# A change to a kernel

A Trainium2 kernel in Tile. Each change is traced through the code before it is run; then its result is given, and at the end why.

## The inputs

From the reference program:

~~~python
kernel_name = 'mk_prb_d2_jaxref_r8_4517a7'
~~~

The reference program's inputs, by name, type and shape:

~~~text
L0_attn_h: float32 [16, 256, 128]
L0_attn_Wqvk: float32 [128, 384]
L0_attn_Wo: float32 [128, 128]
L0_ffn_router_w: float32 [8, 128]
L0_ffn_router_b: float32 [8]
L0_ffn_W: float32 [8, 128, 256]
L0_ffn_V: float32 [8, 128, 256]
L0_ffn_W_out: float32 [8, 256, 128]
L1_attn_Wq: float32 [8, 16, 16]
L1_attn_Wk: float32 [8, 16, 16]
L1_attn_Wv: float32 [8, 16, 16]
L1_attn_W1: float32 [128, 128]
L1_attn_W2: float32 [128, 128]
L1_attn_gn_w: float32 [128]
L1_attn_gn_b: float32 [128]
L1_ffn_Wr: float32 [128, 8]
L1_ffn_br: float32 [8]
L1_ffn_W1: float32 [8, 128, 512]
L1_ffn_b1: float32 [8, 512]
L1_ffn_W2: float32 [8, 512, 128]
L1_ffn_b2: float32 [8, 128]
~~~

## The kernel

This version passes the check below. Parts that the changes do not touch are left out, as marked.

~~~python
import math
from contextlib import ExitStack
from functools import partial
import numpy as np
import concourse.bass as bass
import concourse.tile as tile
from concourse import mybir
from concourse.masks import make_identity
from concourse._compat import with_exitstack
F32 = mybir.dt.float32
BF16 = mybir.dt.bfloat16
I32 = mybir.dt.int32
# ... lines 13 to 17 left out
P = 128
# ... lines 19 to 21 left out
E = 8
CAP = 256
NCH = CAP // 128
DH = 256
H1 = 8
FF = 512
NFC = FF // P
FEW = 512
NFEW = FEW // P
# ... lines 31 to 57 left out
):
    nc = tc.nc
    B, S, D = h.shape
    N = B * S
    NT = N // P
    NBLK = NT // 4
    assert S == 2 * P and D == P
    x_dram = h.rearrange("b s d -> (b s) d").rearrange("(t p) d -> p t d", p=P)
    o_dram = out.rearrange("b s d -> (b s) d").rearrange("(t p) d -> p t d", p=P)
    const = ctx.enter_context(tc.tile_pool(name="const", bufs=1))
    xpool = ctx.enter_context(tc.tile_pool(name="xpool", bufs=1))
    w1pool = ctx.enter_context(tc.tile_pool(name="w1pool", bufs=1))
    dram = ctx.enter_context(tc.tile_pool(name="dram", bufs=1, space=DRAM))
    def bc(ap, shape):
        return ap.to_broadcast(list(shape))
# ... lines 73 to 78 left out
    ident = const.tile([P, P], F32)
# ... lines 80 to 84 left out
    before = const.tile([P, P], F32)
# ... lines 86 to 106 left out
    slots = const.tile([P, FEW], F32)
    nc.gpsimd.iota(slots, pattern=[[1, FEW]], base=0, channel_multiplier=0, allow_small_or_imprecise_dtypes=True)
# ... lines 109 to 119 left out
    carry = const.tile([P, E, NT], F32)
    nc.vector.memset(carry, 1.0)
    nc.vector.memset(carry[:, :, 0:1], 0.0)
    WR = D + E
    xtab = dram.tile([N + FEW, WR], F32)
    ytab = dram.tile([N + CAP, D], F32)
    acc = dram.tile([N + FEW, D], F32)
    big = ctx.enter_context(tc.tile_pool(name="big", bufs=1))
    wk = ctx.enter_context(tc.tile_pool(name="wk", bufs=2))
    ps = ctx.enter_context(tc.tile_pool(name="ps", bufs=8, space=PSUM))
    def bank(shape, name="sc"):
        return ps.tile(shape, F32, tag="sc", name=name)
    chain = {"on": False}
    class InOrder:
        def __init__(self, engine):
            self.engine = engine
            self.last = None
        def __getattr__(self, name):
            f = getattr(self.engine, name)
            def issue(*args, **kw):
                ins = f(*args, **kw)
                if chain["on"] and self.last is not None:
                    tc.add_manual_dep(
                        ins.ins,
                        self.last.name,
# ... lines 145 to 147 left out
                self.last = ins.ins if chain["on"] else None
                return ins
            return issue
    pe, dve, act, pool, sp = (InOrder(e) for e in (nc.tensor, nc.vector, nc.scalar, nc.gpsimd, nc.sync))
    def matmul(*args, **kw):
        return pe.matmul(*args, **kw)
    def transpose(*args):
        return pe.transpose(*args)
    def tt(o, a, b, op, eng=None):
        (eng or dve).tensor_tensor(o, a, b, op)
    xnw = big.tile([P, NT, WR], F32, tag="xnw")
    xnT = big.tile([P, N], F32)
    def ln_stats(mv, t, k):
        st = wk.tile([P, 6], F32, tag="lnst", bufs=4, name="st")
        dve.bn_stats(st, x[:, t, :])
        dve.bn_aggr(mv[:, k, :], st)
    def rsqrt_of(o, var):
# ... lines 165 to 168 left out
        pool.tensor_scalar(o.bitcast(I32), v.bitcast(I32), -0.5, 1597463007.0, ALU.mult, ALU.add)
        for _ in range(3):
            tt(z, o, o, ALU.mult, pool)
            tt(z, z, v, ALU.mult, pool)
            pool.tensor_scalar(z, z, -0.5, 1.5, ALU.mult, ALU.add)
            tt(o, o, z, ALU.mult, pool)
    def normalize(o, t, mv, rstd, k):
        dve.tensor_scalar(o, x[:, t, :], mv[:, k, 0:1], rstd[:, k : k + 1], ALU.subtract, ALU.mult)
    mv0 = big.tile([P, NT, 2], F32)
    rstd0 = big.tile([P, NT], F32)
    def transpose0(i):
        pT = bank([P, 4, P], "pT")
        for k in range(4):
            transpose(pT[:, k, :], xnw[:, 4 * i + k, 0:D], ident)
        act.copy(xnT[:, 512 * i : 512 * i + 512], pT.rearrange("p k n -> p (k n)"))
    def inverse0(i):
        ts = slice(4 * i, 4 * i + 4)
        rsqrt_of(rstd0[:, ts], mv0[:, ts, 1])
    def normalize0(i, ks):
        for t in range(4 * i + ks[0], 4 * i + ks[-1] + 1):
            normalize(xnw[:, t, 0:D], t, mv0, rstd0, t)
# ... lines 190 to 192 left out
    dve.tensor_reduce(r32, ident.rearrange("p (j r) -> p r j", j=4), AX.X, ALU.add)
# ... lines 194 to 196 left out
    dve.tensor_scalar(qm, km, 1.0 / math.sqrt(D), None, ALU.mult)
    kone = r32[:, 16:17]
    spread = w1pool.tile([H0, H0, 8], F32)
    dve.tensor_copy(spread, bc(ident[0:H0, 0:H0].unsqueeze(2), [H0, H0, 8]))
# ... lines 201 to 207 left out
    for n, c0 in ((0, 0), (1, 2 * D)):
# ... lines 209 to 212 left out
            )
    wo_sb = w1pool.tile([P, D], F32)
    for s in range(2):
        for a in range(2):
            for j in range(4):
                r, hd = 64 * s + 32 * a + 8 * j, 8 * (8 * s + 2 * j + a)
                sp.dma_start(wo_sb[r : r + 8, :], Wo[hd : hd + 8, :])
    rw_sb = w1pool.tile([E, D], F32)
    sp.dma_start(rw_sb, router_w)
    rb_sb = w1pool.tile([P, E], F32)
    sp.dma_start(rb_sb, router_b.partition_broadcast(P))
    zeros = big.tile([P, NFEW, WR], F32)
    pool.memset(zeros, 0.0)
    sp.dma_start(xtab[N : N + FEW, :].rearrange("(p r) d -> p r d", p=P), zeros)
    WV_sb = big.tile([P, 2, E, DH], F32, tag="WV")
    Wout_sb = big.tile([P, E, DH // P, D], F32)
    def zero(table, q):
        part = table[q * N // 8 : (q + 1) * N // 8, :].rearrange("(p r) d -> p r d", p=P)
        sp.dma_start(part, zeros[:, :, 0:D])
    def loads0():
        for e in range(0, E, 4):
            es = slice(e, e + 4)
            for k, src in ((0, W), (1, V)):
                for c in range(2):
                    e2 = slice(e + 2 * c, e + 2 * c + 2)
                    sp.dma_start(WV_sb[:, k, e2], src[e2].rearrange("e d f -> d e f"))
                    yield
            for c in range(2):
                e2 = slice(e + 2 * c, e + 2 * c + 2)
                sp.dma_start(Wout_sb[:, e2], W_out[e2].rearrange("e (c p) d -> p e c d", p=P))
                yield
# ... lines 244 to 247 left out
    for i, wsrc in enumerate((Wq, Wk, Wv)):
        sp.dma_start(wst[:, i, :], wsrc.rearrange("h d e -> (h d) e"))
    rW1_sb = w1pool.tile([P, D], F32)
    sp.dma_start(rW1_sb, rW1)
    rW2_sb = w1pool.tile([P, D], F32)
    sp.dma_start(rW2_sb, rW2)
    gnw_sb = w1pool.tile([P, 1], F32)
    sp.dma_start(gnw_sb, gn_w.unsqueeze(1))
    gnb_sb = w1pool.tile([P, 1], F32)
    sp.dma_start(gnb_sb, gn_b.unsqueeze(1))
    wr_sb = w1pool.tile([P, E], F32)
    sp.dma_start(wr_sb, Wr)
    br_sb = w1pool.tile([P, E], F32)
    sp.dma_start(br_sb, br.partition_broadcast(P))
    b1_sb = w1pool.tile([E * NFC, P], F32)
    sp.dma_start(b1_sb, fb1.rearrange("e (c p) -> (e c) p", p=P))
    b2_sb = w1pool.tile([E, D], F32)
    sp.dma_start(b2_sb, fb2)
# ... lines 266 to 268 left out
    def project(n):
        cols = slice(S * n, S * n + S)
        kU = wk.tile([P, 2, S], F32, tag="kU", name="kU")
        qM = wk.tile([P, 2, 2, S], F32, tag="qM", name="qM")
        pq = bank([P, 2, S], "pq")
        pk = bank([P, 2, S], "pk")
        for m, o in ((0, pq), (1, pk)):
            for s in range(2):
                matmul(o[:, s, :], lhsT=wqk[:, m, s, :], rhs=xnT[:, cols], start=True, stop=True)
        for a in range(2):
            act.activation(qM[:, :, a, :], pq, AF.Copy, scale=qm[:, a : a + 1])
        dve.tensor_scalar(kU, pk, kone, None, ALU.add)
        return kU, qM, vas[n % 3]
    def project_v(n):
        pv = bank([P, 2, P], "pv")
        for t in range(2):
            matmul(
                pv[:, t, :],
                lhsT=xnT[:, S * n + t * P : S * n + t * P + P],
                rhs=wqvk_sb[:, D : 2 * D],
# ... lines 289 to 293 left out
    def top(ops, u, js, nm):
        kU, qM, _ = ops
        banks = {j: bank([P, 512], "top") for j in js}
        todo = {j: [] for j in js}
        for j in js:
            r = slice(32 * j, 32 * j + 32)
            if u == 0:
                matmul(banks[j], lhsT=ident_bf, rhs=cmask.rearrange("p j k -> p (j k)"), start=True, stop=True)
                out = banks[j].rearrange("p (s a k) -> p s a k", s=2, a=2)
                for s in range(2):
                    for a in range(2):
                        todo[j].append((out[:, s, a], qM[r, s, a, 0:P], kU[r, s, 0:P], False, P))
            else:
# ... lines 307 to 309 left out
                for a in range(2):
                    todo[j].append((out[:, a], qM[r, s, a, P:S], kU[r, s, :], False, S))
        def after():
            for j in js:
                if u == 0:
                    o = nm[:, 0].rearrange("p (h j) -> p h j", j=4)[:, :, j]
                    i = banks[j].rearrange("p (a k) -> p a k", k=P)
                else:
                    o = nm[:, 1].rearrange("p (h j) -> p h j", j=4)[:, 2 * u - 2 : 2 * u, j]
                    i = banks[j].rearrange("p (a k) -> p a k", a=2)
                dve.tensor_reduce(o, i, AX.X, ALU.max, negate=True)
        return todo, after
    def top_rows(ops, nm):
        qM = ops[1]
        pm = bank([16, S], "pm")
        for c in range(2):
            transpose(pm[:, c * P : c * P + P], nm[:, c, :], ident)
        mT = wk.tile([16, S], F32, tag="mT", name="mT")
        dve.tensor_copy(mT, pm)
        for s in range(2):
            for a in range(2):
                h0 = 8 * s + 4 * a
                sp.dma_start(qM[16:P:32, s, a, :], mT[h0 : h0 + 4, :])
    def weights(ops, u, js, pts):
        kU, qM, _ = ops
        if u not in pts:
            pts[u] = wk.tile([P, 4, 512], F32, tag="pt1" if u == 0 else "pt0", bufs=1 if u == 0 else 2, name="pt")
        pt = pts[u]
        banks = {j: bank([P, 512], "wts") for j in js}
        todo = {j: [] for j in js}
        for j in js:
            r = slice(32 * j, 32 * j + 32)
# ... lines 342 to 348 left out
        def after():
            for j in js:
                act.activation(pt[:, j, :], banks[j], AF.Exp)
            diag = pt[:, js[0] : js[0] + 2, :]
            if u == 0:
                diag, m = diag.rearrange("p j (a q) -> p (j a) q", q=P), 8
            else:
                diag, m = diag.rearrange("p j (a q) -> p (j a) q", q=S)[:, :, 0:P], 4
            return pool.affine_select(
                out=diag,
                in_=diag,
                compare_op=ALU.is_ge,
                fill=0.0,
                base=0,
                pattern=[[0, m], [1, P]],
                channel_multiplier=-1,
            )
        return todo, after
    def together(*parts):
        todo = {}
        for t, _ in parts:
# ... lines 370 to 377 left out
    def values(ops, s, pts, num, dd):
# ... lines 379 to 396 left out
        sv = wk.tile([P, 2, S], F32, tag="sv", name="sv")
        act.copy(sv, av)
        sp.dma_start(dd[8 * s : 8 * s + 8, :].rearrange("(a j) q -> j a q", a=2), sv[2:P:32, :, :])
        for a in range(2):
            r = slice(64 * s + 32 * a, 64 * s + 32 * a + 32)
            sp.dma_start(num[r, :], sv[a:P:4, a, :])
    def denominators(dd):
        dc = wk.tile([P, 32], F32, tag="dc", name="dc")
        sp.dma_start(dc, dd.rearrange("r (c q) -> (r c) q", q=32))
        yield
        yield
        dr = wk.tile([P, 32], F32, tag="dr", name="dr")
        dve.reciprocal(dr, dc)
        di = dram.tile([H0, S], F32, tag="di", bufs=3, name="di")
        sp.dma_start(di.rearrange("r (c q) -> (r c) q", q=32), dr)
        yield
        yield
        den = wk.tile([H0, S], F32, tag="den", name="den")
        sp.dma_start(den, di)
        held["den"] = den
        yield
    def divide(num, den):
        pd = bank([P, S], "pd")
        matmul(pd, lhsT=spread.rearrange("r g d -> r (g d)"), rhs=den, start=True, stop=True)
        wv = wk.tile([P, S], F32, tag="wv", name="wv")
        tt(wv, num, pd, ALU.mult)
        return wv
    def project_out(n, wv):
        po = bank([P, 2, P], "po")
        for c in range(2):
            matmul(po[:, c, :], lhsT=wv[:, c * P : c * P + P], rhs=wo_sb, start=True, stop=True)
        t = 2 * n
        tt(x[:, t : t + 2, :], po, x[:, t : t + 2, :], ALU.add)
    idx = big.tile([P, E, NCH], I32)
    idx1 = big.tile([P, E, NFEW], I32)
    def pairwise(v, tie, nt, tags):
        vj = bc(v.unsqueeze(2), [P, nt, E, E])
        vi = bc(v.unsqueeze(3), [P, nt, E, E])
# ... lines 435 to 437 left out
        tt(g, vj, vi, ALU.is_gt)
        tt(q4, vj, vi, ALU.is_equal)
        tt(q, q, bc(tie.rearrange("p i j -> p (i j)").unsqueeze(1), [P, nt, E * E]), ALU.mult)
# ... lines 441 to 443 left out
    dve.tensor_scalar(rev, eid, -1.0, float(E), ALU.mult, ALU.add)
    lg = wk.tile([P, NT, E], F32, tag="xn1", bufs=1, name="lg")
    rwT = w1pool.tile([P, E], F32)
    def logits(i):
        plog = bank([P, 4, E], "plog")
        for k in range(4):
            t = 4 * i + k
            matmul(plog[:, k, :], lhsT=xnT[:, t * P : t * P + P], rhs=rwT, start=True, stop=True)
        tt(lg[:, 4 * i : 4 * i + 4, :], plog, bc(rb_sb.unsqueeze(1), [P, 4, E]), ALU.add)
    def load_router():
        prw = bank([P, 512], "prw")
        transpose(prw[:, 0:E], rw_sb, ident[0:E, 0:E])
        dve.tensor_copy(rwT, prw[:, 0:E])
    def choose():
        ra = wk.tile([P, 4, NT, E], F32, tag="qTm", name="ra")
        pick = ra[:, 0:2]
        eq, rest = ra[:, 2], ra[:, 3]
        val = wk.tile([P, 2, NT], F32, tag="rt", bufs=3, name="val")
        src = lg
        for k in range(2):
            dve.tensor_reduce(val[:, k, :], src, AX.X, ALU.max)
            tt(eq, src, bc(val[:, k, :].unsqueeze(2), [P, NT, E]), ALU.is_equal)
            tt(eq, eq, bc(rev.unsqueeze(1), [P, NT, E]), ALU.mult)
            yield
            at_ = wk.tile([P, NT], F32, tag="rt", bufs=3, name="at_")
            dve.tensor_reduce(at_, eq, AX.X, ALU.max)
            tt(pick[:, k], eq, bc(at_.unsqueeze(2), [P, NT, E]), ALU.is_equal)
            if k == 0:
                dve.scalar_tensor_tensor(rest, pick[:, 0], -3.0e38, lg, ALU.mult, ALU.add)
                src = rest
            yield
        asg = wk.tile([P, E, NT], F32, tag="qs", name="asg")
        tt(asg.rearrange("p e t -> p t e"), pick[:, 0], pick[:, 1], ALU.add)
        ed = wk.tile([P, NT], F32, tag="rt", bufs=3, name="ed")
        tt(ed, val[:, 1, :], val[:, 0, :], ALU.subtract)
        act.activation(ed, ed, AF.Exp)
        yield
        w0 = wk.tile([P, NT], F32, tag="rt", bufs=3, name="w0")
        dve.tensor_scalar(w0, ed, 1.0, None, ALU.add)
        dve.reciprocal(w0, w0)
        tt(ed, ed, w0, ALU.mult)
        for k, w in ((0, w0), (1, ed)):
            tt(pick[:, k], pick[:, k], bc(w.unsqueeze(2), [P, NT, E]), ALU.mult)
        yield
        tt(xnw[:, :, D : D + E], pick[:, 0], pick[:, 1], ALU.add)
        table = xtab[0:N, :].rearrange("(t p) d -> p t d", p=P)
        find = search(asg, NCH)
        for q in range(8):
            ts = slice(4 * q, 4 * q + 4)
# ... lines 493 to 499 stand in the diff
        matmul(pcnt[:, 1, :], lhsT=ones, rhs=asg_f, start=True, stop=True)
        tot = wk.tile([P, E * NT], F32, tag="qs", name="tot")
        dve.tensor_copy(tot, pcnt[:, 1, :])
        come = wk.tile([P, E * NT], F32, tag="sq", name="come")
        tt(come, pcnt[:, 0, :], asg_f, ALU.add)
        run = wk.tile([P, E, NT], F32, tag="s", name="run")
        run_f = run.rearrange("p e t -> p (e t)")
        dve.tensor_tensor_scan(run_f, carry.rearrange("p e t -> p (e t)"), tot, 0.0, ALU.mult, ALU.add)
        yield
        tt(tot, run_f, tot, ALU.subtract, pool)
        tt(come, come, tot, ALU.add, pool)
        slot_no = bc(slotc[:, 0:nch].unsqueeze(1), [P, E, nch])
        void = wk.tile([P, E, nch], F32, tag="void", bufs=1, name="void")
        tt(void, slot_no, bc(run[:, :, NT - 1 : NT], [P, E, nch]), ALU.is_ge)
        row = wk.tile([P, nch], F32, tag="row", bufs=1, name="row")
        dve.tensor_scalar(row, slotc[:, 0:nch], float(N - (P - 1)), None, ALU.add)
        tt(void, void, bc(row.unsqueeze(1), [P, E, nch]), ALU.mult)
        held["run"] = run
        yield
        yield
        pcT = bank([P, 512], "pcT")
        for h in range(2):
            transpose(pcT[:, h * P : h * P + P], come[:, h * P : h * P + P], ident)
            matmul(
                pcT[:, 2 * P + h : 2 * P + h + 1],
                lhsT=tot[0:1, h * P : h * P + P],
                rhs=ones[0:1, 0:1],
                start=True,
                stop=True,
                skip_group_check=True,
            )
        by = wk.tile([P, 2, P], F32, tag="sq", name="by")
        dve.tensor_copy(by, pcT[:, 0 : 2 * P].rearrange("p (h k) -> p h k", h=2))
        lim = wk.tile([P, 4], F32, tag="lim", bufs=1, name="lim")
        dve.tensor_copy(lim[:, 0:2], pcT[:, 2 * P : 2 * P + 2])
        tag, slot = "kT" if nch == NCH else "qTm", slots[:, 0 : nch * P]
        within = wk.tile([P, 2, nch * P], F32, tag=tag, name="within")
# ... lines 537 to 545 stand in the diff
        held["search"] = within, by, void
        yield
        yield
    def search_expert(e, nch=NCH, idx=idx):
        within, by, void = held["search"]
        pw = bank([P, nch, P], "pw")
        r = slice(32 * (e % 4), 32 * (e % 4) + 32)
        for c in range(nch):
            matmul(
                pw[:, c, :],
                lhsT=within[r, e // 4, c * P : c * P + P],
                rhs=by[r, e // 4, :],
                start=True,
                stop=True,
            )
        leq = wk.tile([P, nch, P - 1], BF16, tag="gp" if nch > NCH else "pw_g", bufs=1 if nch > NCH else 2, name="leq")
        tt(leq, pw[:, :, 0 : P - 1], bc(slotc[:, 0:nch].unsqueeze(2), [P, nch, P - 1]), ALU.is_le)
        o = wk.tile([P, nch], F32, tag="slot", name="slot")
        dve.tensor_reduce(o, leq, AX.X, ALU.add)
        tt(o, o, pw[:, :, P - 1], ALU.add)
        tt(o, o, void[:, e, :], ALU.add, pool)
# ... lines 567 to 572 stand in the diff
        xk = held["xk"][:, e % 3]
        for c in range(NCH):
            pool.indirect_dma_start(
                out=xk[:, c, :],
                out_offset=None,
                in_=xtab,
                in_offset=bass.IndirectOffsetOnAxis(ap=idx[:, e, c : c + 1], axis=0),
            )
        held[e] = [xk]
    def expert_a(e):
        xk = held[e][0]
        pxs = bank([P, CAP], "pxs")
        for c in range(NCH):
            transpose(pxs[:, c * P : c * P + P], xk[:, c, 0:D], ident)
        xsT = wk.tile([P, CAP], F32, tag="sq", name="xsT")
        act.copy(xsT, pxs)
        held[e] = [xk, xsT]
    def expert_b(e):
        xsT = held[e].pop()
        pb = bank([P, 2, CAP], "pb")
        pa = bank([P, 2, CAP], "pa")
# ... lines 594 to 597 left out
        act.activation(sb, pb, AF.Tanh, scale=0.5)
        hT = wk.tile([P, 2, CAP], F32, tag="s", name="ehT")
        dve.scalar_tensor_tensor(sb, sb, 1.0, pb, ALU.add, ALU.mult)
        dve.scalar_tensor_tensor(hT, sb, 0.5, pa, ALU.mult, ALU.mult)
        held[e].append(hT)
    def expert_c(e):
        xk, hT = held.pop(e)
        py = bank([P, 2, D], "py")
        for c in range(2):
            for f in range(2):
                matmul(
                    py[:, c, :],
                    lhsT=hT[:, f, c * P : c * P + P],
                    rhs=Wout_sb[:, e, f, :],
# ... lines 612 to 614 left out
        ys = wk.tile([P, 2, D], F32, tag="rg", name="ys")
        for c in range(2):
            act.activation(ys[:, c, :], py[:, c, :], AF.Copy, scale=xk[:, c, D + e : D + e + 1])
        held[e] = ys
    def scatter(e, c):
        pool.indirect_dma_start(
            out=ytab,
            out_offset=bass.IndirectOffsetOnAxis(ap=idx[:, e, c : c + 1], axis=0),
            in_=held[e][:, c, :],
            in_offset=None,
            compute_op=ALU.add,
        )
    def experts():
        steps = [search_expert, gather, None, expert_a, expert_b, expert_c]
        steps += [partial(scatter, c=c) for c in range(NCH)]
        for portion in range(2 * E + len(steps) - 2):
            for k in reversed(range(len(steps))):
                e, odd = divmod(portion - k, 2)
# ... lines 633 to 635 left out
    def combine(i):
        pool.dma_start(
            out=x[:, 4 * i : 4 * i + 4, :],
            in_=ytab[512 * i : 512 * i + 512, :].rearrange("(t p) d -> p t d", p=P),
            accum_op=ALU.add,
        )
        yield
    lin = np.linspace(np.log(1.0 / 512.0), np.log(1.0 / 32.0), H1)
# ... lines 644 to 647 left out
    kdec = w1pool.tile([P, H1], F32)
    wqk1 = w1pool.tile([P, 2, H1, 16], F32)
    wtok = w1pool.tile([P, 2 * D + E], F32)
    avg = w1pool.tile([P, H1], F32)
    b1T = w1pool.tile([P, E * NFC], F32)
    vms = [w1pool.tile([P, 2, 4, 4, 16], F32, name=f"vm{k}") for k in range(3)]
    prob = big.tile([P, NT, E], F32)
    gate = big.tile([P, NT, E], F32)
    retd = [dram.tile([P, 512], F32, name=f"retd{i}") for i in range(NBLK)]
    gstd = [dram.tile([H1, 512], F32, name=f"gstd{i}") for i in range(NBLK)]
    def prepare1():
        lrow = w1pool.tile([P, H1], F32)
        for hd in range(H1):
            pool.memset(lrow[:, hd : hd + 1], lng[hd])
# ... lines 662 to 666 left out
        act.activation(kdec, lrow, AF.Exp, scale=back)
        lmine = w1pool.tile([P, H1], F32)
        tt(lmine, lrow, blk16, ALU.mult)
        lcol = w1pool.tile([P, 2], F32)
        dve.tensor_reduce(lcol[:, 0:1], lmine, AX.X, ALU.add)
        dve.tensor_scalar(lcol[:, 1:2], lcol[:, 0:1], -1.0, None, ALU.mult)
        yield
        act.activation(qpow, ahead, AF.Exp, scale=lcol[:, 0:1])
        act.activation(kpow, ahead, AF.Exp, scale=lcol[:, 1:2])
        vmean = w1pool.tile([P, 1], F32)
        dve.tensor_reduce(vmean, wst[:, 2, :], AX.X, ALU.add)
        dve.tensor_scalar(vmean, vmean, 1.0 / 16.0, None, ALU.mult)
        dve.tensor_scalar(wst[:, 2, :], wst[:, 2, :], vmean, None, ALU.subtract)
        yield
        for o, i in ((wqk1[:, 0], 0), (wqk1[:, 1], 1), (wtok[:, 0:D], 2), (wtok[:, D + E : 2 * D + E], 1)):
# ... lines 682 to 704 left out
    def transpose1(i, xn1):
        pT = bank([P, 4, P], "pT")
# ... lines 707 to 709 left out
    def retention_in(i):
        cols = slice(512 * i, 512 * i + 512)
        pq = bank([P, 512], "pq1")
        matmul(pq, lhsT=wqk1[:, 0].rearrange("p h e -> p (h e)"), rhs=xnT[:, cols], start=True, stop=True)
        qTm = wk.tile([P, 2, 512], F32, tag="qTm", name="qTm")
# ... lines 715 to 721 left out
    def scores1(n, ops1, s, gs):
        qTm, kT = ops1
# ... lines 724 to 732 left out
        pool.affine_select(
# ... lines 734 to 736 left out
            fill=0.0,
# ... lines 738 to 768 left out
    def retained(n, ops1, s, tok, rg):
        qTm, _ = ops1
        vm, st = tok
        pret = bank([P, S], "pret")
        for t in range(2):
            for a in range(2):
                for j in range(4):
                    matmul(
# ... lines 777 to 781 left out
                        skip_group_check=True,
                    )
        c = slice((n % 2) * S + P, (n % 2) * S + S)
        for a in range(2):
            matmul(
                pret[:, P:S],
                lhsT=st.rearrange("p h d -> p (h d)"),
                rhs=qTm[:, a, c],
                start=False,
                stop=True,
                skip_group_check=True,
            )
        half = rg[:, (n % 2) * S : (n % 2) * S + S]
        tt(
            half.rearrange("p (c n) -> p c n", c=2),
            pret.rearrange("p (c n) -> p c n", c=2),
            bc(qpow.unsqueeze(1), [P, 2, P]),
            ALU.mult,
# ... lines 800 to 803 left out
    def variance(n, sq, pvar):
        matmul(pvar[:, (n % 2) * S : (n % 2) * S + S], lhsT=avg, rhs=sq, start=True, stop=True)
    def group_std(i, rg, pvar):
        sp.dma_start(retd[i], rg)
        v8 = wk.tile([H1, 512], F32, tag="v8", bufs=1, name="v8")
        act.copy(v8, pvar)
        dv = dram.tile([H1, 512], F32, tag="dv", bufs=2, name="dv")
        sp.dma_start(dv, v8)
        yield
        yield
        vc = wk.tile([P, 32], F32, tag="vc", name="vc")
        sp.dma_start(vc, dv.rearrange("r (c q) -> (r c) q", q=32))
        yield
        yield
        vr = wk.tile([P, 32], F32, tag="vr", name="vr")
        rsqrt_of(vr, vc)
        sp.dma_start(gstd[i].rearrange("r (c q) -> (r c) q", q=32), vr)
        yield
    def gates(i):
        p = prob[:, 4 * i : 4 * i + 4, :]
        red = wk.tile([P, 4], F32, tag="red", name="red")
        dve.tensor_reduce(red, p, AX.X, ALU.max)
        tt(p, p, bc(red.unsqueeze(2), [P, 4, E]), ALU.subtract)
        act.activation(p, p, AF.Exp)
        yield
        dve.tensor_reduce(red, p, AX.X, ALU.add)
        dve.reciprocal(red, red)
        tt(p, p, bc(red.unsqueeze(2), [P, 4, E]), ALU.mult)
        g = pairwise(p, lower_eq, 4, ("pw_g", "pw_q"))
        yield
        cnt = wk.tile([P, 4, E], F32, tag="cnt", name="cnt")
        gp = wk.tile([P, 4, E, E], F32, tag="gp", bufs=1, name="gp")
        tt(gp, g, bc(p.unsqueeze(2), [P, 4, E, E]), ALU.mult, pool)
        dve.tensor_reduce(cnt, g, AX.X, ALU.add)
        dve.tensor_scalar(cnt, cnt, 1.5, None, ALU.is_lt)
        yield
        cum = wk.tile([P, 4, E], F32, tag="cum", name="cum")
        dve.tensor_reduce(cum, gp, AX.X, ALU.add)
        dve.tensor_scalar(cum, cum, TOP_P, None, ALU.is_lt)
        tt(cum, cum, cnt, ALU.max)
        tt(gate[:, 4 * i : 4 * i + 4, :], p, cum, ALU.mult)
        rows = xtab[512 * i : 512 * i + 512, :].rearrange("(t p) d -> p t d", p=P)
        sp.dma_start(rows[:, :, D:WR], gate[:, 4 * i : 4 * i + 4, :])
        yield
    def layer1(i):
# ... lines 849 to 857 left out
        xn1 = wk.tile([P, 4, D], F32, tag="xn1", bufs=1, name="xn1")
# ... lines 859 to 861 left out
        rows = xtab[512 * i : 512 * i + 512, :].rearrange("(t p) d -> p t d", p=P)
        sp.dma_start(rows[:, :, 0:D], xn1)
# ... lines 864 to 867 left out
        rg = wk.tile([P, 512], F32, tag="rg", name="rg")
# ... lines 869 to 877 left out
        tok1 = tokens(2 * i + 1)
        scores1(2 * i + 1, ops1, s1, (0, 1))
        yield
        tok1 = state(tok1)
        scores1(2 * i + 1, ops1, s1, (2, 3))
        yield
        sq0 = retained(2 * i, ops1, s0, tok0, rg)
        yield
        pvar = bank([H1, 512], "pvar")
        sq1 = retained(2 * i + 1, ops1, s1, tok1, rg)
        yield
# ... lines 889 to 895 stand in the diff
        done.add(i)
    def norms0():
        for i in range(2, NBLK + 4):
            for half in range(2):
                if i < NBLK:
                    for t in (4 * i + 2 * half, 4 * i + 2 * half + 1):
                        ln_stats(mv0, t, t)
                    if half == 1:
                        inverse0(i)
                if 2 <= i - 2 < NBLK:
                    normalize0(i - 2, (2 * half, 2 * half + 1))
                if half == 0 and 2 <= i - 3 < NBLK:
                    transpose0(i - 3)
                if half == 1 and 2 <= i - 3 < NBLK:
# ... lines 910 to 915 left out
    def load1():
        for q in range(E):
            sp.dma_start(fW1_sb[:, q, :], fW1[q])
            yield
            sp.dma_start(fW2_sb[:, q, :, :], fW2[q].rearrange("(c p) d -> p c d", p=P))
            yield
            zero(acc, q)
            yield
    NF = 8
    def after(portion, *gens):
        return [portion, [g for g in gens]]
    beside = [after(0, loads0()), after(0, norms0(), choose(), experts()), after(22, prepare1())]
# ... lines 928 to 934 stand in the diff
                try:
                    next(gens[0])
                    break
# ... lines 938 to 943 stand in the diff
        ops[n] = project(n)
        project_v(n)
    maxima[0] = wk.tile([P, 2, 16], F32, tag="nm", name="nm")
    for u in range(3):
        together(top(ops[0], u, (0, 1), maxima[0]), top(ops[0], u, (2, 3), maxima[0]))
    top_rows(ops[0], maxima[0])
    chain["on"] = True
    prev = None
    fW1_sb = fW2_sb = None
    for n in range(B):
        pts = {}
        num = wk.tile([P, S], F32, tag="num", name="num")
        dd = dram.tile([H0, S], F32, tag="dd", bufs=3, name="dd")
        if n + 1 < B:
            maxima[n + 1] = wk.tile([P, 2, 16], F32, tag="nm", name="nm")
        sums = denominators(prev[1]) if prev is not None else iter(())
        for u in range(3):
            for js, others in (((0, 1), (2, 3)), ((2, 3), (0, 1))):
                parts = [weights(ops[n], u, others, pts)]
                if n + 1 < B:
                    parts.insert(0, top(ops[n + 1], u, js, maxima[n + 1]))
                together(*parts)
# ... lines 966 to 972 stand in the diff
            top_rows(ops[n + 1], maxima[n + 1])
        if n + 2 < B:
            project_v(n + 2)
        values(ops[n], 0, pts, num, dd)
        if prev is not None:
            wv = divide(prev[0], held["den"])
        values(ops[n], 1, pts, num, dd)
        fill()
        if prev is not None:
            project_out(n - 1, wv)
        prev = num, dd
        fill()
        if n == 8:
# ... lines 986 to 1128 stand in the diff
                for i in range(NBLK):
                    add_gathered(i)
            for i in range(NBLK):
                dense(i, e)
# ... lines 1133 to 1145 stand in the diff
    "L0_attn_Wo",
    "L0_ffn_router_w",
    "L0_ffn_router_b",
    "L0_ffn_W",
    "L0_ffn_V",
    "L0_ffn_W_out",
    "L1_attn_Wq",
    "L1_attn_Wk",
    "L1_attn_Wv",
    "L1_attn_W1",
    "L1_attn_W2",
    "L1_attn_gn_w",
# ... lines 1158 to 1166 left out
def kernel(**inputs):
    import concourse.bacc as _bacc
    from concourse.bass_utils import run_bass_kernel_spmd as _run
    nc = _bacc.Bacc("TRN2", target_bir_lowering=False, num_devices=1)
    arrays, args = {}, []
    for name in _INS:
        a = np.ascontiguousarray(inputs[name])
        arrays[f"in_{name}_dram"] = a
        args.append(
            nc.dram_tensor(f"in_{name}_dram", a.shape, mybir.dt.from_np(a.dtype), kind="ExternalInput").ap()
        )
    for i, (shape, dtype) in enumerate(_OUTS):
        dt = mybir.dt.from_np(np.dtype(dtype))
        args.append(nc.dram_tensor(f"out_{i}_dram", shape, dt, kind="ExternalOutput").ap())
# ... lines 1181 to 1185 left out
~~~

## The check

Each version is built for the chip and then run in the instruction-level simulator with its race detector on. The run must end, and the outputs must be finite and agree with the reference within bounds. A version can fail by a data race, a semaphore race, a deadlock, NaN or inf, wrong values, a read of memory that it has not written, or a refusal by the build. The simulator fills memory that was never written with NaN and refuses most reads of bytes that still belong to an earlier tile. Tile gives a tile its slot at its first write; tiles of one tag take their slots in the order in which the code first writes them, while other ready work may be reordered; a deadlock over slots is found when the kernel is built.

## Change 1, to the kernel above

~~~diff
--- before.py
+++ after.py
@@ -493,7 +493,7 @@
             sp.dma_start(table[:, ts, :], xnw[:, ts, :])
             next(find, None)
             yield
-    def search(asg, nch):
+    def search(asg, nch, both=False):
         pcnt = bank([P, 2, E * NT], "pcnt")
         asg_f = asg.rearrange("p e t -> p (e t)")
         matmul(pcnt[:, 0, :], lhsT=before, rhs=asg_f, start=True, stop=True)
@@ -537,9 +537,10 @@
         pool.tensor_copy(lim[:, 2:4], by[:, :, P - 1])
         past = wk.tile([P, 2, nch * P], F32, tag=tag, name="past")
         for h in range(2):
-            pool.tensor_scalar(within[:, h, :], slot, lim[:, h : h + 1], None, ALU.is_ge)
-            pool.tensor_scalar(past[:, h, :], slot, lim[:, 2 + h : 3 + h], None, ALU.is_ge)
-        tt(within, within, past, ALU.subtract, pool)
+            eng = dve if both and h == 0 else pool
+            eng.tensor_scalar(within[:, h, :], slot, lim[:, h : h + 1], None, ALU.is_ge)
+            eng.tensor_scalar(past[:, h, :], slot, lim[:, 2 + h : 3 + h], None, ALU.is_ge)
+            tt(within[:, h, :], within[:, h, :], past[:, h, :], ALU.subtract, eng)
         yield
         for h in range(2):
             pool.tensor_copy(by[:, h, P - 1 : P], tile0)
@@ -567,6 +568,7 @@
         pool.tensor_copy(idx[:, e, :], o)
     held = {}
     done = set()
+    counts = big.tile([1, E], I32)
     def gather(e):
         if e == 0:
             held["xk"] = wk.tile([P, 3, NCH, WR], F32, tag="qTm", name="xk")
@@ -889,7 +891,10 @@
         variance(2 * i, sq0, pvar)
         variance(2 * i + 1, sq1, pvar)
         yield
-        later = group_std(i, rg, pvar), gates(i)
+        later = [group_std(i, rg, pvar), gates(i)]
+        if i == NBLK - 1:
+            held["later"] = later
+            return
         while later:
             later = [g for g in later if next(g, later) is not later]
             yield
@@ -928,7 +933,7 @@
     starts = [max(58 + 10 * i, (2 * i + 2) * NF + 3) for i in range(NBLK)]
     beside += [after(starts[i], combine(i)) for i in range(NBLK)]
     beside += [after(starts[i] + 4, layer1(i)) for i in range(NBLK - 1)]
-    at = {"portion": 0}
+    at = {"portion": 0, "us": 0.0}
     def fill():
         for start, gens in beside:
             while gens and start <= at["portion"]:
@@ -938,6 +943,173 @@
                 except StopIteration:
                     gens.pop(0)
         at["portion"] += 1
+    loads = {}
+    def load_gating(i):
+        if i == 0:
+            loads["most"] = wk.tile([P, 4, 512], F32, tag="pt1", bufs=1, name="loads")
+        if i % 3 < 2:
+            rb, gs = loads["most"][:, 2 * (i % 3)], loads["most"][:, 2 * (i % 3) + 1]
+        else:
+            rb, gs = (wk.tile([P, 512], F32, tag="gs", bufs=2, name=name) for name in ("rb", "gs"))
+        sp.dma_start(rb, retd[i])
+        sp.dma_start(gs, bc(gstd[i].unsqueeze(1), [H1, 16, 512]))
+        loads[i] = rb, gs
+    def gate_in(i):
+        rb, gs = loads.pop(i)
+        cols = slice(512 * i, 512 * i + 512)
+        pg = bank([P, 512], "pg")
+        matmul(pg, lhsT=rW1_sb, rhs=xnT[:, cols], start=True, stop=True)
+        rT = wk.tile([P, 512], F32, tag="qM", name="rT")
+        dve.scalar_tensor_tensor(rT, rb, gnw_sb, gs, ALU.mult, ALU.mult)
+        dve.tensor_scalar(rT, rT, gnb_sb, None, ALU.add)
+        si = wk.tile([P, 512], F32, tag="kU", name="si")
+        act.activation(si, pg, AF.Tanh, scale=0.5)
+        dve.scalar_tensor_tensor(si, si, 1.0, pg, ALU.add, ALU.mult)
+        dve.scalar_tensor_tensor(rT, si, 0.5, rT, ALU.mult, ALU.add)
+        pgt = bank([E, 4, P], "pgt")
+        for k in range(4):
+            transpose(pgt[:, k, :], gate[:, 4 * i + k, :], ident)
+        gT = wk.tile([E, 4, P], F32, tag="sv", name="gT")
+        act.copy(gT, pgt)
+        loads[i] = rT, gT
+    def gate_out(i):
+        rT, gT = loads.pop(i)
+        xb = x[:, 4 * i : 4 * i + 4, :]
+        po = bank([P, 4, P], "po1")
+        for k in range(4):
+            matmul(
+                po[:, k, :],
+                lhsT=rT[:, k * P : k * P + P],
+                rhs=rW2_sb,
+                start=(k == 0),
+                stop=False,
+                skip_group_check=True,
+            )
+        for k in range(4):
+            matmul(po[:, k, :], lhsT=gT[:, k, :], rhs=b2_sb, start=False, stop=True, skip_group_check=True)
+        tt(xb, po, xb, ALU.add)
+    def expert(e, xT):
+        hT = wk.tile([P, NFC, 512], F32, tag="pt0", name="hT")
+        for f in range(NFC):
+            ph = bank([P, 512], "ph")
+            matmul(ph, lhsT=fW1_sb[:, e, f * P : f * P + P], rhs=xT, start=True, stop=True)
+            bias = b1T[:, e * NFC + f : e * NFC + f + 1]
+            if f % 4 == 3:
+                dve.tensor_scalar(hT[:, f, :], ph, bias, 0.0, ALU.add, ALU.max)
+            else:
+                act.activation(hT[:, f, :], ph, AF.Relu, bias=bias)
+        py = bank([P, 4, P], "py1")
+        for k in range(4):
+            for f in range(NFC):
+                matmul(
+                    py[:, k, :],
+                    lhsT=hT[:, f, k * P : k * P + P],
+                    rhs=fW2_sb[:, e, f, :],
+                    start=(f == 0),
+                    stop=(f == NFC - 1),
+                )
+        return py
+    def dense(i, e):
+        py = expert(e, xnT[:, 512 * i : 512 * i + 512])
+        for k in range(4):
+            t = 4 * i + k
+            dve.scalar_tensor_tensor(
+                x[:, t, :], py[:, k, :], gate[:, t, e : e + 1], x[:, t, :], ALU.mult, ALU.add
+            )
+    xcs = {}
+    def gather1(e):
+        if e % 3 == 0:
+            tag = ("s", "s", "qTm")[e // 3]
+            xcs["of"] = wk.tile([P, 3 if e + 1 < E - 1 else 1, NFEW, WR], F32, tag=tag, name="xc")
+        xc = xcs["of"][:, e % 3]
+        for c in range(NFEW):
+            pool.indirect_dma_start(
+                out=xc[:, c, :],
+                out_offset=None,
+                in_=xtab,
+                in_offset=bass.IndirectOffsetOnAxis(ap=idx1[:, e, c : c + 1], axis=0),
+            )
+        xcs[e] = xc
+    def gathered(e, xc):
+        pT = bank([P, NFEW, P], "pT")
+        for c in range(NFEW):
+            transpose(pT[:, c, :], xc[:, c, 0:D], ident)
+        xcT = wk.tile([P, FEW], F32, tag="kU", name="xcT")
+        act.copy(xcT, pT.rearrange("p k n -> p (k n)"))
+        py = expert(e, xcT)
+        ys = wk.tile([P, NFEW, D], F32, tag="rg", name="ys1")
+        for c in range(NFEW):
+            act.activation(ys[:, c, :], py[:, c, :], AF.Copy, scale=xc[:, c, D + e : D + e + 1])
+            pool.indirect_dma_start(
+                out=acc,
+                out_offset=bass.IndirectOffsetOnAxis(ap=idx1[:, e, c : c + 1], axis=0),
+                in_=ys[:, c, :],
+                in_offset=None,
+                compute_op=ALU.add,
+            )
+    def add_gathered(i):
+        pool.dma_start(
+            out=x[:, 4 * i : 4 * i + 4, :],
+            in_=acc[512 * i : 512 * i + 512, :].rearrange("(t p) d -> p t d", p=P),
+            accum_op=ALU.add,
+        )
+    def store(i):
+        sp.dma_start(o_dram[:, 4 * i : 4 * i + 4, :], x[:, 4 * i : 4 * i + 4, :])
+    def last():
+        for _ in denominators(prev[1]):
+            yield 1.5
+        wv = divide(prev[0], held["den"])
+        yield 1.0
+        project_out(B - 1, wv)
+        for portion, _ in enumerate(layer1(NBLK - 1)):
+            yield 1.5 if portion < 7 else 0.5
+        std, top_p = held["later"]
+        for k, _ in enumerate(top_p):
+            next(std)
+            yield 2.0
+        asg = wk.tile([P, E, NT], F32, tag="qs", name="asg1")
+        dve.tensor_scalar(asg.rearrange("p e t -> p t e"), gate, 0.0, None, ALU.is_gt)
+        next(std, None)
+        yield 1.0
+        for k, _ in enumerate(search(asg, NFEW, both=True)):
+            if "run" in held:
+                dve.tensor_copy(counts, held.pop("run")[0:1, :, NT - 1])
+            if k not in (2, 5):
+                yield (2.0, 1.5, 0.0, 3.5, 0.0)[k]
+            next(std, None)
+        for _ in std:
+            pass
+        done.add(NBLK - 1)
+        for e in range(E - 1):
+            search_expert(e, NFEW, idx1)
+            gather1(e)
+            yield 1.0
+    def turn(us):
+        at["us"] += us
+        while at["us"] > 0 and other:
+            cost, what, i = other[0]
+            if i not in done:
+                at["us"] = 0.0
+                return
+            other.pop(0)
+            what(i)
+            at["us"] -= cost
+    def whole(i):
+        dense(i, E - 1)
+    WHOLE, IN, OUT = 7.4, 1.4, 2.0
+    other = [(WHOLE, whole, i) for i in range(4)]
+    other += [(0.0, load_gating, 0), (0.0, load_gating, 1)]
+    for i in range(NBLK):
+        if i < NBLK - 1:
+            other.append((IN, gate_in, i))
+        if i + 2 < NBLK - 1:
+            other.append((0.0, load_gating, i + 2))
+        if i > 0:
+            other.append((OUT, gate_out, i - 1))
+        if i in (3, 5):
+            other.append((WHOLE, whole, 4 + i // 5))
+    n = NBLK - 1
+    other += [(0.0, load_gating, n), (WHOLE, whole, n - 1), (IN, gate_in, n), (WHOLE, whole, n), (OUT, gate_out, n)]
     ops = {}
     maxima = {}
     for n in range(2):
@@ -966,7 +1138,7 @@
                 next(sums, None)
                 fill()
                 if n + 1 == B:
-                    fill()
+                    turn(4.5)
         if n + 2 < B:
             ops[n + 2] = project(n + 2)
         if n + 1 < B:
@@ -986,143 +1158,14 @@
             fW1_sb = big.tile([P, E, FF], F32, tag="WV", name="fW1_sb")
             fW2_sb = big.tile([P, E, NFC, D], F32, tag="xnw", name="fW2_sb")
             beside.append(after(0, load1()))
-    def gated(i):
-        rb = wk.tile([P, 512], F32, tag="rg", name="rb")
-        sp.dma_start(rb, retd[i])
-        gs = wk.tile([P, 512], F32, tag="gs", bufs=2, name="gs")
-        for hd in range(H1):
-            sp.dma_start(gs[16 * hd : 16 * hd + 16, :], gstd[i][hd].partition_broadcast(16))
-        yield
-        cols = slice(512 * i, 512 * i + 512)
-        xb = x[:, 4 * i : 4 * i + 4, :]
-        pg = bank([P, 512], "pg")
-        matmul(pg, lhsT=rW1_sb, rhs=xnT[:, cols], start=True, stop=True)
-        si = wk.tile([P, 512], F32, tag="kU", name="si")
-        act.activation(si, pg, AF.Tanh, scale=0.5)
-        dve.scalar_tensor_tensor(si, si, 1.0, pg, ALU.add, ALU.mult)
-        rT = wk.tile([P, 512], F32, tag="qM", name="rT")
-        dve.scalar_tensor_tensor(rT, rb, gnw_sb, gs, ALU.mult, ALU.mult)
-        dve.tensor_scalar(rT, rT, gnb_sb, None, ALU.add)
-        dve.scalar_tensor_tensor(rT, si, 0.5, rT, ALU.mult, ALU.add)
-        pgt = bank([E, 4, P], "pgt")
-        for k in range(4):
-            transpose(pgt[:, k, :], gate[:, 4 * i + k, :], ident)
-        gT = wk.tile([E, 4, P], F32, tag="sv", name="gT")
-        act.copy(gT, pgt)
-        yield
-        po = bank([P, 4, P], "po1")
-        for k in range(4):
-            matmul(po[:, k, :], lhsT=rT[:, k * P : k * P + P], rhs=rW2_sb, start=True, stop=False)
-            matmul(po[:, k, :], lhsT=gT[:, k, :], rhs=b2_sb, start=False, stop=True)
-        tt(xb, po, xb, ALU.add)
-        yield
-    def expert(e, xT):
-        hT = wk.tile([P, NFC, 512], F32, tag="pt0", name="hT")
-        for f in range(NFC):
-            ph = bank([P, 512], "ph")
-            matmul(ph, lhsT=fW1_sb[:, e, f * P : f * P + P], rhs=xT, start=True, stop=True)
-            bias = b1T[:, e * NFC + f : e * NFC + f + 1]
-            if f % 4 == 3:
-                dve.tensor_scalar(hT[:, f, :], ph, bias, 0.0, ALU.add, ALU.max)
-            else:
-                act.activation(hT[:, f, :], ph, AF.Relu, bias=bias)
-        py = bank([P, 4, P], "py1")
-        for k in range(4):
-            for f in range(NFC):
-                matmul(
-                    py[:, k, :],
-                    lhsT=hT[:, f, k * P : k * P + P],
-                    rhs=fW2_sb[:, e, f, :],
-                    start=(f == 0),
-                    stop=(f == NFC - 1),
-                )
-        return py
-    def dense(i, e):
-        py = expert(e, xnT[:, 512 * i : 512 * i + 512])
-        for k in range(4):
-            t = 4 * i + k
-            dve.scalar_tensor_tensor(
-                x[:, t, :], py[:, k, :], gate[:, t, e : e + 1], x[:, t, :], ALU.mult, ALU.add
-            )
-    def gather1(e):
-        xc = wk.tile([P, NFEW, WR], F32, tag="s", name="xc")
-        for c in range(NFEW):
-            pool.indirect_dma_start(
-                out=xc[:, c, :],
-                out_offset=None,
-                in_=xtab,
-                in_offset=bass.IndirectOffsetOnAxis(ap=idx1[:, e, c : c + 1], axis=0),
-            )
-        return xc
-    def gathered(e, xc):
-        pT = bank([P, NFEW, P], "pT")
-        for c in range(NFEW):
-            transpose(pT[:, c, :], xc[:, c, 0:D], ident)
-        xcT = wk.tile([P, FEW], F32, tag="kU", name="xcT")
-        act.copy(xcT, pT.rearrange("p k n -> p (k n)"))
-        py = expert(e, xcT)
-        ys = wk.tile([P, NFEW, D], F32, tag="rg", name="ys1")
-        for c in range(NFEW):
-            act.activation(ys[:, c, :], py[:, c, :], AF.Copy, scale=xc[:, c, D + e : D + e + 1])
-            pool.indirect_dma_start(
-                out=acc,
-                out_offset=bass.IndirectOffsetOnAxis(ap=idx1[:, e, c : c + 1], axis=0),
-                in_=ys[:, c, :],
-                in_offset=None,
-                compute_op=ALU.add,
-            )
-    def add_gathered(i):
-        pool.dma_start(
-            out=x[:, 4 * i : 4 * i + 4, :],
-            in_=acc[512 * i : 512 * i + 512, :].rearrange("(t p) d -> p t d", p=P),
-            accum_op=ALU.add,
-        )
-    def store(i):
-        sp.dma_start(o_dram[:, 4 * i : 4 * i + 4, :], x[:, 4 * i : 4 * i + 4, :])
-    def last():
-        yield from denominators(prev[1])
-        wv = divide(prev[0], held["den"])
-        yield
-        project_out(B - 1, wv)
-        yield
-        yield from layer1(NBLK - 1)
-        asg = wk.tile([P, E, NT], F32, tag="qs", name="asg1")
-        dve.tensor_scalar(asg.rearrange("p e t -> p t e"), gate, 0.0, None, ALU.is_gt)
-        for _ in search(asg, NFEW):
-            if "run" in held:
-                dve.tensor_copy(counts, held.pop("run")[0:1, :, NT - 1])
-            yield
-        for e in range(E - 1):
-            search_expert(e, NFEW, idx1)
-            yield
-    def whole(i):
-        dense(i, E - 1)
-        yield
-    def beside_last():
-        todo = [(i, gated(i)) for i in range(NBLK)] + [(i, whole(i)) for i in range(NBLK)]
-        active = []
-        while todo or active:
-            for item in [t for t in todo if t[0] in done][: 2 - len(active)]:
-                todo.remove(item)
-                active.append(item[1])
-            if active:
-                g = active.pop(0)
-                if next(g, held) is held:
-                    continue
-                active.append(g)
-            yield
-    counts = big.tile([1, E], I32)
     held.pop("run")
-    beside.append(after(0, last()))
-    other = beside_last()
-    while any(gens for _, gens in beside):
+    for us in last():
         fill()
-        next(other, None)
-    for _ in other:
-        pass
+        turn(us)
+    while other:
+        turn(8.0)
     chain["on"] = False
     few = [nc.values_load(counts[0:1, e : e + 1], min_val=0, max_val=N) for e in range(E - 1)]
-    xc = {e: gather1(e) for e in range(2)}
     for e in range(E - 1):
         with tc.If(few[e] > FEW) as many:
             if e == E - 2:
@@ -1133,13 +1176,11 @@
                 if e == E - 2:
                     store(i)
         with many.Else():
-            gathered(e, xc.pop(e))
+            gathered(e, xcs[e])
             if e == E - 2:
                 for i in range(NBLK):
                     add_gathered(i)
                     store(i)
-        if e + 2 < E - 1:
-            xc[e + 2] = gather1(e + 2)
 _INS = [
     "L0_attn_h",
     "L0_attn_Wqvk",
~~~

### Trace

1. The hunks in order.
 - `search` gains `both`; half 0 of `within`/`past` can go to `dve`.
 - `counts` [1,E] moves earlier.
 - `layer1` leaves its two tail generators in `held["later"]` for the last block.
 - `at` gains `"us"`.
 - New helpers: `load_gating` (tags pt1, gs), `gate_in` (qM, kU, sv), `gate_out`, `expert` (pt0, PSUM tag sc), `dense`, `gather1` (s, s, qTm), `gathered`, `last`, `turn`, and the list `other`.
 - In the attention loop for n = B-1, the second `fill()` becomes `turn(4.5)`.
 - The tail loop is replaced by `fill(); turn(us)`, then `turn(8.0)`.
 - The `If`/`Else` part uses `xcs[e]`.

2. Sizes. `search` transposes `come` in two chunks of 128 columns, which are E*NT = 256 columns. So NT = 32, N = 4096, B = 16 and NBLK = 8. Each n makes 6 fills in the u/js loop and 2 after it, matching NF = 8. For n = 15 the loop covers portions 120 to 125.

3. `search` with `both=True`: are the operands legal? All are SBUF, and `tt` per half keeps the same start partition for its inputs. For h = 0 the `dve` ops read `lim[:, 0:1]` and `lim[:, 2:3]`, the latter written by `pool.tensor_copy(lim[:, 2:4], ...)`. Tile tracks that cross-engine dependency. Closed.

4. `counts`: who writes it before `values_load`? `last` copies `held.pop("run")[0:1, :, NT - 1]` into it. The stale `run` from layer 0 is removed by `held.pop("run")` before `last()` is iterated, and search sets a new one before a yield. Closed.

5. `gate_out`: `start=(k == 0)` once for the bank, then no start. By the Trainium skill's PSUM page, the first start clears the written-bits of the whole 2 KiB bank on the quadrants written. Columns of k = 1..3 are then overwritten by their first matmul, and the `gT` matmuls add. M is 128, so all quadrants are covered. Closed.

6. `load_gating`: `loads["most"]` takes tag pt1, one slot, which `pts[0]` also uses. Could it be written while `values` still needs `pts[0]`? That depends on where `turn` reaches it. The head of `other` is four entries `(7.4, whole, i)`, then the two loads. By hand over the six turns of n = 15:
 - turn 1: 4.5, whole(0), -2.9.
 - turn 2: 1.6, whole(1), -5.8.
 - turn 3: -1.3, nothing.
 - turn 4: 3.2, whole(2), -4.2.
 - turn 5: 0.3, whole(3), -7.1.
 - turn 6: -2.6, nothing.

 No load runs inside the loop. In `last`, 1.5 gives -1.1 and the next 1.5 gives 0.4, so `load_gating(0)` comes after `values`. The pt1 question closes.

7. Is `i in done` true at those turns? `starts[3] = max(88, 67) = 88`, so `layer1(3)` starts at portion 92. At turn 5 (u = 2, first js) the portion has reached 125, so it has had over 30 calls. The printed yields of `layer1` plus the five or so of `group_std` and `gates` are well under that, though lines 849 to 877 are partly left out. The starts of blocks 0..2 are earlier still. The guard does not hold the wholes back.

8. Are the weights there for `whole`? `load1` is appended at n == 8 (about portion 72) and has 24 yields, so it ends near 96. `dense(i, 7)` at 120 finds all eight experts' `fW1_sb`/`fW2_sb`. Closed.

9. `whole` calls `expert`, which takes `hT = wk.tile([P, NFC, 512], F32, tag="pt0")` with the pool's bufs = 2. `weights` takes `tag="pt1" if u == 0 else "pt0"`, with 2 slots for u > 0. Who holds pt0 at each turn?
 - u = 0, turns 1 and 2: the previous n's `values` are issued, `pts[1]` and `pts[2]` of n = 15 do not exist, and whole(0), whole(1) take and free slots.
 - u = 1, first js: `pts[1]` is written by the `act.activation(pt[:, j, :], ..., AF.Exp)` of `after`, one slot. Turn 3 does nothing.
 - u = 1, second js: turn 4 runs whole(2). Its `hT` takes the second slot, read by `py` matmuls and freed.
 - u = 2, first js: `pts[2]` takes that second slot. Turn 5 runs whole(3), whose `hT` needs a third.

10. Can `pts[1]` or `pts[2]` be free at turn 5? Their contents are consumed by `values(ops[n], 0, pts, ...)` and `values(ops[n], 1, pts, ...)`, both written after the u loop. The body of `values` is partly left out, but the masks show the roles: u = 0 holds 2 s by 2 a blocks of 128 queries, u = 1 and u = 2 hold [2, 256] queries for one s each (`top` indexes them by `2 * u - 2`). So each s needs its own pt0 tile. Moreover `pts[2]` is still to be half written in the second js of u = 2, since `others` is (2,3) first and (0,1) next. Both slots are live.

11. Could the scheduler issue `values` ahead of whole(3)? `chain["on"] = True` is set before the n loop, and `InOrder.issue` adds a manual dependency from each instruction to the last one on its engine. On PE the order is: whole(3)'s `ph` matmuls, its `py` matmuls, the u = 2 second-half weights, then `values`. `py` reads `hT`; `hT`'s first write on `act` waits for a pt0 slot; a slot is released only after `values` matmuls, which the chain places behind `py`. The second half of `pts[2]` also sits behind this. The cycle closes, with no lucky order out of it.

12. Does the passing code avoid this? There the slot held a second `fill()`, and the printed generators in `beside` at that time take no pt0 tile; `expert` ran only after the n loop. So the clash is new with `turn(4.5)`.

13. Other places briefly. `gather1` with tags s, s, qTm makes three tiles of [3 or 1, 4, 136] floats, long-lived until the `If` part. The two s slots are full from e = 3, and `search` tiles tagged s precede them. `load_gating` for i % 3 == 2 takes both gs slots. Neither is reached before the pt0 cycle in build order.

14. Weighing: the PSUM, `counts` and pt1 suspicions close. The pt0 cycle follows from fixed arithmetic and the chain, on every schedule, and a slot deadlock is found at build. The expected outcome is a deadlock at whole(3), in the last sequence's u = 2.

Verdict before the run: it deadlocks (chance of passing: 6 in 100).

### Result

The version deadlocked.

~~~text
DeadlockException: Deadlock detected!
Tile hT_5410 (needed by I-5413, InstActivation from kernel.py::140) is waiting for a slot of tag 'pt0' of pool 'wk' (bufs=2); all of that tag's slots are held by pt_5262, pt_5378.
If the tiles on a line above must be live at the same time, raise bufs= for their tag or give some of them another tag.
  line 1222, in kernel: with tile.TileContext(nc) as tc:
~~~

## Trying a fix

Step 9 found it, with steps 10 and 11: `hT_5410` is the hidden tile of `whole(3)` at turn 5, while `pt_5262` and `pt_5378` are `pts[1]` and `pts[2]`. A repair can keep `turn` from `expert` while both await `values`; `u == 2` is exactly that span.

~~~diff
--- before.py
+++ after.py
@@ -1138,5 +1138,5 @@
                 next(sums, None)
                 fill()
-                if n + 1 == B:
+                if n + 1 == B and u < 2:
                     turn(4.5)
         if n + 2 < B:
~~~

Four turns stay, at u = 0 and 1, where at most one `pt0` slot is held; they run blocks 0 to 2 and end at -4.2. In `last`, three yields of 1.5 give 0.3, so `whole(3)` follows `values`. The `fill` count is unchanged, so `combine(7)` at portion 131 still precedes the final `layer1`. The remaining risk is a hidden fault in the new tail, such as a tag shared with left-out lines. Chance of passing: 77 in 100.

The patched version passed the check.

The run confirms that with no `turn` at u = 2 the slot deadlock is gone, and no second fault shows under this check; the patched version was not run on a chip. The patch cures the fault for the check. It gives up the two turns of u = 2, of which only the fifth ran a block: `whole(3)` is now written among the steps of `last` instead of in the loop. The printed lines show no other turn at which `expert` runs while both `pt0` slots are held.

## Why change 1 failed

A tag has at most as many live tiles as `bufs`, and a slot comes free only after its tile's last use, here a read by the `values` matmuls; the message shows both slots of `pt0` held. With `chain["on"] = True`, `InOrder` keeps each engine's program order, so a reader written behind the waiting tile's own instructions on the same engine cannot come first.

In the passing kernel `expert` ran only after the loop, when no `pt` tile was needed.

On a chip. The build stops while the instructions are being ordered, so no program exists and nothing reaches a chip.

The trace in hindsight. The forecast of a deadlock was right. Step 9's slot count with step 11's chain decided it. The recount agrees: the fifth turn starts at 0.3, and the waiting instruction is an `InstActivation`, as step 11 said. Step 1 lists `expert` and `dense` among the new helpers, but the diff only moves them up from below the loop; `gathered` is moved as well, and `gather1` and `last` are older helpers that the diff moves and rewrites.

Step 10 rested in part on left-out lines of `values`, from which the last use of each tile is inferred; the message's two held `pt` tiles support it, and that `pts[2]` is still to be half written follows from printed lines. Step 11 reads the chain from a call whose last lines, 145 to 147, are left out. Step 7 used a yield count with left-out lines; an `hT` that waits behind two `pt` tiles shows that the guard let an `expert` call through at the fifth or sixth turn, though the message does not name which block it was for. Step 13's open places, the `s`, `qTm` and `gs` tags, stand unchanged in the patched version, so none is a fault under this check.

To carry over. When work from a later phase is moved into an unfinished loop whose engines are chained in program order, count the live tiles of each tag it allocates at the exact turn where it runs. A slot freed only by an instruction chained behind the new one can never be obtained.
